# A change to a kernel

A Trainium2 kernel in Tile for eight cores. Each change is traced through the code before it is run; then its result is given, and at the end why.

## The inputs

From the reference program:

~~~python
kernel_name = 'mk_xattn_ffn_d1_seqx_r4_647808'
~~~

The reference program's inputs, by name, type and shape, before any split over the cores:

~~~text
x: bfloat16 [64, 128, 256]
ctx_1024: bfloat16 [64, 128, 256]
L0_xattn_igate_w: bfloat16 [8, 768]
L0_xattn_igate_b: bfloat16 [8]
L0_xattn_fgate_w: bfloat16 [8, 768]
L0_xattn_fgate_b: bfloat16 [8]
L0_xattn_ln_scale: bfloat16 [256]
L0_ffn_w1: bfloat16 [1024, 256]
L0_ffn_conv_w: bfloat16 [1024, 1, 3]
L0_ffn_conv_b: bfloat16 [1024]
L0_ffn_w2: bfloat16 [256, 1024]
~~~

## The kernel

This version passes the check below.

~~~python
import math
import ml_dtypes
import numpy as np
from concourse import bass, mybir
from concourse.libnrt import PhysicalAddress
from concourse.replica_groups import get_dma_mask_from_physical, logical_to_physical_core_id
AX = ("core_a", "core_b", "hbm")
BF = mybir.dt.bfloat16
F32 = mybir.dt.float32
F16 = mybir.dt.float16
I16 = mybir.dt.int16
ALU = mybir.AluOpType
ACT = mybir.ActivationFunctionType
AXL = mybir.AxisListType
ET = mybir.EngineType
NB = 8
GB = 4
FB = 2
NP = NB // FB
NH = 8
DH = 32
D = 256
HID = 1024
MAGIC = 1536.0
def input_shard_spec():
    return {"x": (AX, None, None), "ctx_1024": (AX, None, None)}
def _merge(*gens):
    todo = []
    for order, chunks in enumerate(gens):
        for i, c in enumerate(chunks):
            todo.append(((i + 0.5) / len(chunks), order, c))
    for _, _, c in sorted(todo, key=lambda t: (t[0], t[1])):
        c()
def kernel(tc, ins, outs):
    nc = tc.nc
    V, S, G, T = nc.vector, nc.scalar, nc.gpsimd, nc.tensor
    x, ctx, out = ins["x"], ins["ctx_1024"], outs[0]
    bf = ml_dtypes.bfloat16
    r = np.arange(128)
    head = np.array([4 * (n % 2) + 2 * (n // 4) + (n // 2) % 2 for n in range(NH)])
    maskh = (r[:, None] % 8 == head[None, :]).astype(np.float32)
    negm = np.where(r[:, None] <= r[None, :], 0.0, -1e30)
    cls = (r // 8) % 4
    sel = np.stack([cls == 3, cls < 2, (cls == 2) * 1.0 - (cls == 3) * 1.0, cls == 1, (cls > 1) * -1.0, (cls == 0) * 1.0 - (cls == 1) * 1.0], 1)
    c_all = nc.inline_tensor(np.concatenate([
        np.concatenate([np.eye(128), maskh, negm], 1).astype(bf),
        np.concatenate([np.eye(128), sel], 1).astype(np.float32).view(bf),
        np.eye(128).astype(np.float16).view(bf)], 1))
    cpool = tc.tile_pool(name="const", bufs=1)
    wpool = tc.tile_pool(name="work", bufs=2)
    ppool = tc.tile_pool(name="psum", bufs=2, space=bass.MemoryType.PSUM)
    dpool = tc.tile_pool(name="dram", bufs=1, space=bass.MemoryType.DRAM)
    with cpool as cp, wpool as wp, ppool as pp, dpool as dp:
        def aux(shape, dt, name):
            return pp.tile(shape, dt, name=name, tag="aux", bufs=2)
        cst = cp.tile([128, 660], BF, name="cst")
        idb, mskh, neg = cst[:, 0:128], cst[:, 128:136], cst[:, 136:264]
        cft = cst[:, 264:532].bitcast(F32)
        idh = cst[:, 532:660].bitcast(F16)
        idf = cft[:, 0:128]
        alp, bet, gam, alp2, bet2, gam2 = (cft[:, 128 + i:129 + i] for i in range(6))
        xa = [cp.tile([128, n, D], BF, name=f"xa{i}") for i, n in enumerate((FB, FB, 2 * FB))]
        ca = [cp.tile([128, n, D], BF, name=f"ca{i}") for i, n in enumerate((FB, FB, 2 * FB))]
        xs = [xa[0][:], xa[1][:], xa[2][:, 0:FB], xa[2][:, FB:2 * FB]]
        cx = [ca[0][:], ca[1][:], ca[2][:, 0:FB], ca[2][:, FB:2 * FB]]
        xr = x[:, :, :].rearrange("b p d -> p b d")
        cr = ctx[:, :, :].rearrange("b p d -> p b d")
        wgr = cp.tile([64, 768], BF, name="wgr")
        gbr = cp.tile([128, 2], BF, name="gbr")
        w1s = cp.tile([128, 8, D], BF, name="w1s")
        w2s = cp.tile([128, 2, HID], BF, name="w2s")
        cbb = cp.tile([128, 8], BF, name="cbb")
        lnb = cp.tile([128, D], BF, name="lnb")
        cwd = dp.tile([3, HID], BF, name="cwd")
        cwb = cp.tile([128, 3, HID], BF, name="cwb")
        ld = nc.sync.dma_start
        def load(i, lo, hi):
            ld(out=xa[i][:], in_=xr[:, lo:hi])
            ld(out=ca[i][:], in_=cr[:, lo:hi])
        load(0, 0, FB)
        ld(out=cst[:], in_=c_all[:, :])
        for i, nm in enumerate(("igate", "fgate")):
            src = ins[f"L0_xattn_{nm}_w"][:, :].unsqueeze(0).to_broadcast([4, 8, 768])
            ld(out=wgr[32 * i:32 * i + 32, :], in_=src)
        load(1, FB, 2 * FB)
        for i, nm in enumerate(("igate", "fgate")):
            src = ins[f"L0_xattn_{nm}_b"][:].rearrange("(o n u) -> o n u", o=1, u=1).to_broadcast([16, 8, 1])
            ld(out=gbr[:, i:i + 1], in_=src)
        ld(out=w1s[:], in_=ins["L0_ffn_w1"][:, :].rearrange("(m p) d -> p m d", p=128))
        ld(out=cwd[:], in_=ins["L0_ffn_conv_w"][:, :, :].rearrange("h o j -> (o j) h"))
        load(2, 2 * FB, 4 * FB)
        ld(out=lnb[:], in_=ins["L0_xattn_ln_scale"][:].rearrange("(o n) -> o n", o=1).to_broadcast([128, D]))
        ld(out=cwb[:].rearrange("p j h -> p (j h)"), in_=cwd[:].rearrange("j h -> (j h)").rearrange("(o n) -> o n", o=1).to_broadcast([128, 3 * HID]))
        ld(out=cbb[:], in_=ins["L0_ffn_conv_b"][:].rearrange("(m p) -> p m", p=128))
        ld(out=w2s[:], in_=ins["L0_ffn_w2"][:, :].rearrange("(m p) d -> p m d", p=128))
        S.preload_act_table_set("natural_log_exp_and_others")
        ones = cp.tile([128, 128], BF, name="ones")
        G.memset(ones[:], 1.0)
        onesf = cp.tile([128, 128], F32, name="onesf")
        G.memset(onesf[:], 1.0)
        mhalf = cp.tile([128, 2], F32, name="mhalf")
        G.memset(mhalf[:], -0.5)
        lnc = cp.tile([128, 1], F32, name="lnc")
        G.memset(lnc[:], 0.5 * math.log(DH))
        epsc = cp.tile([128, 1], F32, name="epsc")
        G.memset(epsc[:], 1e-5)
        mag = cp.tile([128, 1], F32, name="mag")
        G.memset(mag[:], -MAGIC)
        vaug = [cp.tile([128, FB, NH, DH + 2], BF, name=f"vaug{g}") for g in range(NP)]
        for t in vaug:
            G.memset(t[:, :, :, DH:DH + 1], 1.0)
            G.memset(t[:, :, :, DH + 1:DH + 2], -1.0)
        xqTs = [cp.tile([128, 2, FB, 130], BF, name=f"xqT{g}") for g in range(2)]
        for t in xqTs:
            G.memset(t[:, :, :, 0:1], 0.0)
            G.memset(t[:, :, :, 129:130], 0.0)
        cbf = cp.tile([128, 8], F32, name="cbf")
        wg = cp.tile([128, 6, 64], BF, name="wg")
        gbf = cp.tile([128, 2], F32, name="gbf")
        def gate_weights():
            pw = aux([128, 6, 64], BF, "pw")
            for k in range(6):
                T.transpose(pw[:, k], wgr[:, k * 128:(k + 1) * 128], idb[0:64, 0:64])
            S.copy(wg[:], pw[:])
        qT = [cp.tile([128, FB, 2, 128], BF, name=f"qT{g}") for g in range(NP)]
        kT = [cp.tile([128, FB, 2, 128], BF, name=f"kT{g}") for g in range(NP)]
        lnq = {}
        def ln1(g):
            h = {}
            def ctxt():
                pt = pp.tile([128, FB, 2, 128], BF, name="pt", tag="mm")
                for f in range(FB):
                    for k in range(2):
                        T.transpose(pt[:, f, k], cx[g][:, f, k * 128:(k + 1) * 128], idb)
                S.copy(kT[g][:], pt[:])
            def stats():
                mv = wp.tile([128, FB, 2], F32, name="mv1")
                st = wp.tile([128, FB, 6], F32, name="st1")
                for f in range(FB):
                    V.bn_stats(st[:, f], xs[g][:, f])
                for f in range(FB):
                    V.bn_aggr(mv[:, f], st[:, f])
                rs = wp.tile([128, FB], F32, name="rs1")
                if g < 2:
                    S.activation(rs[:], mv[:, :, 1], ACT.Ln, bias=epsc[:])
                    S.activation(rs[:], rs[:], ACT.Exp, scale=-0.5)
                else:
                    G.tensor_scalar(rs[:], mv[:, :, 1], 1e-5, 0.0, op0=ALU.add, op1=ALU.add)
                    G.tensor_tensor(rs[:], rs[:], mhalf[:], op=ALU.pow)
                h["mv"], h["rs"] = mv, rs
            def apply():
                q = wp.tile([128, FB, D], BF, name="q")
                for f in range(FB):
                    V.tensor_scalar(q[:, f], xs[g][:, f], h["mv"][:, f, 0:1], h["rs"][:, f:f + 1], op0=ALU.subtract, op1=ALU.mult)
                h["q"] = q
            def trans():
                q = h["q"]
                pt = pp.tile([128, FB, 2, 128], BF, name="pt", tag="mm")
                for f in range(FB):
                    for k in range(2):
                        T.transpose(pt[:, f, k], q[:, f, k * 128:(k + 1) * 128], idb)
                S.copy(qT[g][:], pt[:])
            def va():
                G.tensor_copy(vaug[g][:, :, :, 0:DH], cx[g].rearrange("p f (h e) -> p f h e", h=NH))
            return [ctxt, stats, apply, trans, va]
        Dm = [cp.tile([128, 2, 2, FB, 256], BF, name=f"Dm{g}") for g in range(NP)]
        en = [cp.tile([128, GB, NH], F32, name=f"en{g}") for g in range(2)]
        def gates(g):
            h = {}
            def c0():
                if g == 0:
                    V.tensor_copy(gbf[:], gbr[:])
                pz = aux([128, 2, 128], F32, "pz")
                for ty in (1, 0):
                    for k in range(6):
                        for bb in range(GB):
                            T.matmul(pz[32 * bb:32 * bb + 32, ty], lhsT=wg[:, k, 32 * ty:32 * ty + 32], rhs=(qT if k < 2 else kT)[g * 2 + bb // FB][:, bb % FB, k % 2], start=(k == 0), stop=(k == 5))
                ab = wp.tile([128, 128], F32, name="ab")
                S.activation(ab[:], pz[:, 1], ACT.Abs, bias=gbf[:, 1:2])
                S.activation(ab[:], ab[:], ACT.Exp, scale=-1.0)
                S.activation(ab[:], ab[:], ACT.Ln, bias=1.0)
                z0 = wp.tile([128, 128], F32, name="z0")
                V.tensor_scalar(z0[:], pz[:, 1], gbf[:, 1:2], 0.0, op0=ALU.add, op1=ALU.min)
                h.update(pz=pz, ab=ab, z0=z0)
            def c0b():
                pz, ab, z0 = h["pz"], h["ab"], h["z0"]
                cs = wp.tile([128, 128], F32, name="cs")
                V.tensor_tensor_scan(cs[:], z0[:], ab[:], 0.0, op0=ALU.add, op1=ALU.subtract)
                a = wp.tile([128, 128], F32, name="a")
                V.scalar_tensor_tensor(a[:], pz[:, 0], gbf[:, 0:1], cs[:], op0=ALU.add, op1=ALU.subtract)
                h.update(cs=cs, a=a)
            def c1():
                cs, a = h["cs"], h["a"]
                Mt = wp.tile([128, 128], F32, name="Mt")
                V.tensor_tensor_scan(Mt[:], a[:], a[:], -3.0e38, op0=ALU.max, op1=ALU.max)
                at = wp.tile([128, 128], F32, name="at")
                S.activation(at[:], a[:], ACT.Identity, scale=alp2, bias=bet2)
                mt = wp.tile([128, 128], F32, name="mt")
                S.activation(mt[:], Mt[:], ACT.Identity, scale=alp, bias=bet)
                Mh = wp.tile([128, 128], BF, name="Mh")
                V.tensor_copy(Mh[:], Mt[:])
                ah = wp.tile([128, 128], BF, name="ah")
                V.tensor_copy(ah[:], a[:])
                Rb = wp.tile([128, 1, 128], BF, name="Rb")
                V.scalar_tensor_tensor(Rb[:, 0], Mh[:], gam, mt[:], op0=ALU.mult, op1=ALU.add)
                Rms = []
                for hf in range(2):
                    Rm = wp.tile([128, NH // 2, 128], BF, name=f"Rm{hf}")
                    V.tensor_tensor(Rm[:], Rb[:].to_broadcast([128, 4, 128]), mskh[:, 4 * hf:4 * hf + 4].unsqueeze(2).to_broadcast([128, 4, 128]), op=ALU.mult)
                    Rms.append(Rm)
                Lb = wp.tile([128, 128], BF, name="Lb")
                V.scalar_tensor_tensor(Lb[:], ah[:], gam2, at[:], op0=ALU.mult, op1=ALU.add)
                V.tensor_tensor(cs[:], cs[:], Mt[:], op=ALU.add)
                h.update(Rm=Rms, Lb=Lb)
            def c3():
                pm = aux([128, GB, NH], F32, "pm")
                T.matmul(pm[:], lhsT=h["cs"][:], rhs=idf.rearrange("p (b c h) -> p b c h", b=GB, c=4)[:, :, 0], start=True, stop=True)
                S.activation(en[g][:], pm[:], ACT.Exp, scale=-1.0, bias=lnc[:])
                G.tensor_scalar(en[g][:], en[g][:], 1e-6 * math.sqrt(DH), 0.0, op0=ALU.add, op1=ALU.add)
            def dm(u, hf):
                def run():
                    for f in range(FB):
                        pd = pp.tile([128, 512], F32, name="pd", tag="mm")
                        p0 = 32 * (2 * u + f)
                        T.matmul(pd[:], lhsT=idb, rhs=neg.unsqueeze(1).to_broadcast([128, 4, 128]), start=True, stop=False)
                        T.matmul(pd[:], lhsT=h["Lb"][p0:p0 + 32], rhs=h["Rm"][hf][p0:p0 + 32], start=False, stop=True)
                        S.activation(Dm[g * 2 + u][:, hf, :, f], pd[:].rearrange("p (i s) -> p i s", i=2), ACT.Exp)
                return run
            return [c0, c0b, c1, dm(0, 0), dm(0, 1), c3, dm(1, 0), dm(1, 1)]
        mw, wts = {}, {}
        W1 = cp.tile([128, 2, 3, HID], BF, name="W1")
        W2 = cp.tile([128, 8, D], BF, name="W2")
        def wmean(nm, w, u):
            def run():
                if u == 0:
                    mw[nm] = cp.tile([128, 2], F32, name=f"sa{nm}")
                junk = wp.tile([128, 1024], BF, name="junk", bufs=1)
                S.activation(junk[:], w[:].rearrange("p m d -> p (m d)")[:, 1024 * u:1024 * u + 1024], ACT.Abs, accum_out=mw[nm][:, u:u + 1])
            return run
        def wscale(nm):
            def run():
                sa = mw[nm]
                ps = aux([128, 1], F32, "ps")
                for u in range(2):
                    T.matmul(ps[:], lhsT=onesf[:], rhs=sa[:, u:u + 1], start=(u == 0), stop=(u == 1))
                m_ = cp.tile([128, 1], F32, name=f"mw{nm}")
                V.tensor_scalar(m_[:], ps[:], 1.0 / (HID * D), 1e-5, op0=ALU.mult, op1=ALU.max)
                mr = cp.tile([128, 1], F32, name=f"mr{nm}")
                V.reciprocal(mr[:], m_[:])
                mw[nm] = (m_, mr)
            return run
        def wtern(nm, w):
            def run():
                wt = cp.tile([128, 2048], F16, name=f"wt{nm}")
                V.tensor_scalar(wt[:], w[:].rearrange("p m d -> p (m d)"), mw[nm][1][:], MAGIC, op0=ALU.mult, op1=ALU.add)
                V.tensor_scalar(wt[:], wt[:], MAGIC - 1.0, MAGIC + 1.0, op0=ALU.max, op1=ALU.min)
                wts[nm] = wt
            return run
        w1T = cp.tile([128, 2, HID], BF, name="w1T")
        def w1trans(k):
            def run():
                wt = wts["1"][:].rearrange("p (m d) -> p m d", m=8)
                pt = pp.tile([128, 8, 128], F16, name="ptw", tag="mm")
                for m in range(8):
                    T.transpose(pt[:, m], wt[:, m, k * 128:(k + 1) * 128], idh)
                S.activation(w1T[:, k], pt[:].rearrange("p m h -> p (m h)"), ACT.Identity, bias=mag[:])
            return run
        def w1fold(k, j):
            def run():
                eng = G if j == 2 else V
                eng.tensor_tensor(W1[:, k, j], w1T[:, k], cwb[:, j], op=ALU.mult)
            return run
        def w2trans(half):
            def run():
                wt = wts["2"][:].rearrange("p (m d) -> p m d", m=2)
                pt = pp.tile([128, 4, 2, 128], F16, name="ptv", tag="mm")
                for kk in range(4):
                    k = half * 4 + kk
                    for m in range(2):
                        T.transpose(pt[:, kk, m], wt[:, m, k * 128:(k + 1) * 128], idh)
                S.activation(W2[:, half * 4:(half + 1) * 4], pt[:].rearrange("p k m d -> p k (m d)"), ACT.Identity, bias=mag[:])
            return run
        ys = [cp.tile([128, FB, D], BF, name=f"ys{g}") for g in range(NP)]
        x2s, mxs = {}, {}
        def attn(g, fast=False):
            h = {}
            def qkm(hf):
                def run():
                    pq = pp.tile([128, 2, FB, 2, 128], F32, name="pq", tag="qk")
                    for f in range(FB):
                        for j in range(2):
                            for i2 in range(2):
                                p0 = 32 * (2 * hf + i2)
                                T.matmul(pq[:, i2, f, j], lhsT=kT[g][p0:p0 + 32, f, j], rhs=qT[g][p0:p0 + 32, f, j], start=True, stop=True)
                    h[hf] = pq
                return run
            def cm(hf):
                def run():
                    if hf == 0:
                        h["C"] = wp.tile([128, 2, 2, FB, 256], BF, name="C")
                    V.tensor_tensor(h["C"][:, hf].rearrange("p i f s -> p i (f s)"), h[hf][:].rearrange("p i f j s -> p i (f j s)"), Dm[g][:, hf].rearrange("p i f s -> p i (f s)"), op=ALU.mult)
                return run
            def num(f):
                def run():
                    pn = aux([128, NH, DH + 2], F32, "pn")
                    for n in range(NH):
                        i, j = n % 4, n // 4
                        T.matmul(pn[:, n], lhsT=h["C"][:, i // 2, i % 2, f, j * 128:(j + 1) * 128], rhs=vaug[g][:, f, n], start=True, stop=True)
                    h["pn", f] = pn
                return run
            def norm():
                b = g * FB
                eps = 1e-6 * math.sqrt(DH)
                den = wp.tile([128, FB, NH, 1], F32, name="den")
                hS = wp.tile([128, FB, NH, DH], F32, name="hS")
                h["hS"] = hS
                for sg in range(2):
                    for f in range(FB):
                        other = en[b // GB][:, b % GB + f] if sg == 0 else den[:, f, :, 0]
                        V.scalar_tensor_tensor(den[:, f, :, 0], h["pn", f][:, :, DH + sg], eps, other, op0=ALU.add, op1=ALU.max)
                V.reciprocal(den[:], den[:])
                if fast:
                    for f in range(FB):
                        V.tensor_tensor(hS[:, f], h["pn", f][:, :, 0:DH], den[:, f].to_broadcast([128, NH, DH]), op=ALU.mult)
                    return
                sh = wp.tile([128, 2, FB], F32, name="sh")
                h["sh"] = sh
                junk = wp.tile([128, D], BF, name="junk2")
                for f in range(FB):
                    V.tensor_tensor_reduce(hS[:, f], h["pn", f][:, :, 0:DH], den[:, f].to_broadcast([128, NH, DH]), 1.0, 0.0, ALU.mult, ALU.add, sh[:, 0, f:f + 1])
                    S.activation(junk[:], hS[:, f].rearrange("p h e -> p (h e)"), ACT.Square, accum_out=sh[:, 1, f:f + 1])
            def stat():
                h["r"], h["nmr"] = moments(h["sh"], True)
            def apply():
                t = wp.tile([128, FB, D], F32, name="t1")
                for f in range(FB):
                    S.activation(t[:, f], h["hS"][:, f].rearrange("p h e -> p (h e)"), ACT.Identity, scale=h["r"][:, f:f + 1], bias=h["nmr"][:, f:f + 1])
                    G.tensor_tensor(t[:, f], t[:, f], lnb[:], op=ALU.mult)
                h["t"] = t
            def resid():
                x2 = wp.tile([128, FB, D], F32, name="x2", bufs=4)
                mx = wp.tile([128, 2, FB], F32, name="mx")
                junk = wp.tile([128, D], BF, name="junk2")
                for f in range(FB):
                    V.tensor_tensor_reduce(x2[:, f], h["t"][:, f], xs[g][:, f], 1.0, 0.0, ALU.add, ALU.add, mx[:, 0, f:f + 1])
                    S.activation(junk[:], x2[:, f], ACT.Square, accum_out=mx[:, 1, f:f + 1])
                x2s[g], mxs[g] = x2, mx
            def fstat():
                h["mv"], h["r"] = bn_moments([h["hS"][:, f].rearrange("p h e -> p (h e)") for f in range(FB)])
            def fapply():
                t = wp.tile([128, FB, D], F32, name="t1")
                for f in range(FB):
                    V.scalar_tensor_tensor(t[:, f], h["hS"][:, f].rearrange("p h e -> p (h e)"), h["mv"][:, f, 0:1], lnb[:], op0=ALU.subtract, op1=ALU.mult)
                h["t"] = t
            def fresid():
                x2 = wp.tile([128, FB, D], F32, name="x2", bufs=4)
                for f in range(FB):
                    V.scalar_tensor_tensor(x2[:, f], h["t"][:, f], h["r"][:, f:f + 1], xs[g][:, f], op0=ALU.mult, op1=ALU.add)
                x2s[g] = x2
            head = [qkm(0), cm(0), qkm(1), cm(1), num(0), num(1), norm]
            return head + ([fstat, fapply, fresid] if fast else [stat, apply, resid])
        def bn_moments(rows):
            mv = wp.tile([128, FB, 2], F32, name="mv2")
            rr = wp.tile([128, FB], F32, name="rr2")
            st = wp.tile([128, FB, 6], F32, name="st2")
            for f in range(FB):
                V.bn_stats(st[:, f], rows[f])
            for f in range(FB):
                V.bn_aggr(mv[:, f], st[:, f])
            S.activation(rr[:], mv[:, :, 1], ACT.Ln, bias=epsc[:])
            S.activation(rr[:], rr[:], ACT.Exp, scale=-0.5)
            return mv, rr
        def moments(s, full):
            nm = wp.tile([128, FB], F32, name="nm_")
            v = wp.tile([128, FB], F32, name="v_")
            q = wp.tile([128, FB], F32, name="q_")
            V.tensor_scalar(nm[:], s[:, 0], -1.0 / D, 0.0, op0=ALU.mult, op1=ALU.add)
            V.tensor_scalar(v[:], s[:, 1], 1.0 / D, 1e-5, op0=ALU.mult, op1=ALU.add)
            V.tensor_tensor(q[:], nm[:], nm[:], op=ALU.mult)
            V.tensor_tensor(v[:], v[:], q[:], op=ALU.subtract)
            rr = wp.tile([128, FB], F32, name="r_")
            G.tensor_tensor(rr[:], v[:], mhalf[:], op=ALU.pow)
            if full:
                V.tensor_tensor(nm[:], nm[:], rr[:], op=ALU.mult)
            return rr, nm
        def quant(g, fast=False):
            h = {}
            def c0():
                c = wp.tile([128, FB, D], F32, name="c")
                h["am"] = wp.tile([128, FB], F32, name="amx")
                if fast:
                    mv, h["r"] = bn_moments([x2s[g][:, f] for f in range(FB)])
                    for f in range(FB):
                        V.tensor_scalar(c[:, f], x2s[g][:, f], mv[:, f, 0:1], None, op0=ALU.subtract)
                else:
                    h["r"], nm = moments(mxs[g], False)
                    for f in range(FB):
                        S.activation(c[:, f], x2s[g][:, f], ACT.Identity, bias=nm[:, f:f + 1])
                V.tensor_reduce(h["am"][:], c[:], axis=AXL.X, op=ALU.max, apply_absolute_value=True)
                h["c"] = c
            def c1():
                rr = h["r"]
                d = wp.tile([128, 3, FB], F32, name="d_")
                V.tensor_tensor(d[:, 0], h["am"][:], rr[:], op=ALU.mult)
                V.tensor_scalar(d[:, 0], d[:, 0], 1e-5, 1.0 / 127.0, op0=ALU.max, op1=ALU.mult)
                V.reciprocal(d[:, 1], d[:, 0])
                V.tensor_tensor(d[:, 1], d[:, 1], rr[:], op=ALU.mult)
                V.tensor_scalar(d[:, 2], d[:, 0], mw["1"][0][:], None, op0=ALU.mult)
                h["d"] = d
            def c2():
                d = h["d"]
                ch = wp.tile([128, FB, D], F16, name="ch")
                xq = wp.tile([128, FB, D], BF, name="xq")
                for f in range(FB):
                    V.tensor_scalar(ch[:, f], h["c"][:, f], d[:, 1, f:f + 1], MAGIC, op0=ALU.mult, op1=ALU.add)
                    (V if fast else G).tensor_scalar(xq[:, f], ch[:, f], -MAGIC, d[:, 2, f:f + 1], op0=ALU.add, op1=ALU.mult)
                h["xq"] = xq
            def c3():
                pt = aux([128, 2, FB, 128], BF, "ptq")
                for f in range(FB):
                    for k in range(2):
                        T.transpose(pt[:, k, f], h["xq"][:, f, k * 128:(k + 1) * 128], idb)
                S.copy(xqTs[g % 2][:, :, :, 1:129], pt[:])
            return [c0, c1, c2, c3]
        hss, bufd = {}, {}
        def ffn1(g, fs=(0, 1)):
            lo, hi = fs[0], fs[-1] + 1
            n = (hi - lo) * 128
            def tile(m):
                def run():
                    if m == 0 and lo == 0:
                        hss[g] = wp.tile([128, 8, FB * 128], BF, name="hs")
                    ph = pp.tile([128, n], F32, name="ph", tag="mm")
                    i = 0
                    for j in range(3):
                        for k in range(2):
                            T.matmul(ph[:], lhsT=W1[:, k, j, m * 128:(m + 1) * 128], rhs=xqTs[g % 2][:, k, lo:hi, j:j + 128], start=(i == 0), stop=(i == 5))
                            i += 1
                    S.activation(hss[g][:, m, lo * 128:hi * 128], ph[:], ACT.Silu, bias=cbf[:, m:m + 1])
                return run
            return [tile(m) for m in range(8)]
        def ffn2(g, fs=(0, 1)):
            h = {}
            lo, nf = fs[0], len(fs)
            n = nf * 128
            tail = nf == 1
            def buf(name, k, dt, bufs):
                if lo == 0:
                    bufd[name] = wp.tile([128, k, FB * 128], dt, name=name, bufs=bufs)
                return bufd[name][:, :, lo * 128:lo * 128 + n]
            def c0():
                hs = hss[g][:, :, lo * 128:lo * 128 + n]
                ha = buf("ha", 8, I16, 1)
                for u in range(2):
                    V.tensor_scalar(ha[:, 4 * u:4 * u + 4], hs[:, 4 * u:4 * u + 4].bitcast(I16), 0x7FFF, None, op0=ALU.bitwise_and)
                h["hb"] = ha.bitcast(BF)
            def c1():
                hb = h["hb"]
                f1 = buf("f1", 4, BF, 1)
                V.tensor_tensor(f1, hb[:, 0:4], hb[:, 4:8], op=ALU.max)
                V.tensor_tensor(f1[:, 0:2], f1[:, 0:2], f1[:, 2:4], op=ALU.max)
                f3 = wp.tile([128, nf, 128], BF, name=f"f3{n}")
                V.tensor_tensor(f3[:].rearrange("p f t -> p (f t)"), f1[:, 0], f1[:, 1], op=ALU.max)
                pf = aux([128, nf, 128], BF, "pf")
                for f in range(nf):
                    T.transpose(pf[:, f], f3[:, f], idb)
                h["pf"] = pf
            def c2():
                am = wp.tile([128, nf], F32, name=f"am2{n}")
                V.tensor_reduce(am[:], h["pf"][:], axis=AXL.X, op=ALU.max)
                V.tensor_scalar(am[:], am[:], 1e-5, 1.0 / 127.0, op0=ALU.max, op1=ALU.mult)
                sb = wp.tile([128, nf, 1], BF, name=f"sb{n}")
                with nc.allow_low_precision(reason="bf16 quantisation scale, the same one dequantises"):
                    V.reciprocal(sb[:, :, 0], am[:])
                dg = wp.tile([128, nf, 128], BF, name=f"dg{n}")
                (V if tail else G).tensor_tensor(dg[:], idb.unsqueeze(1).to_broadcast([128, nf, 128]), sb[:].to_broadcast([128, nf, 128]), op=ALU.mult)
                iv = wp.tile([128, nf], F32, name=f"iv{n}")
                V.reciprocal(iv[:], sb[:, :, 0])
                V.tensor_scalar(iv[:], iv[:], mw["2"][0][:], None, op0=ALU.mult)
                pb = aux([128, n], F32, "pb")
                T.matmul(pb[:], lhsT=ones[:], rhs=dg[:].rearrange("p f t -> p (f t)"), start=True, stop=True)
                sbc = wp.tile([128, 1, n], BF, name=f"sbc{n}")
                S.copy(sbc[:, 0], pb[:])
                h.update(iv=iv, sbc=sbc)
            def c3():
                hi = buf("hi", 8, I16, 1)
                hq = buf("hq", 8, BF, 2)
                for u in range(2):
                    sl = slice(4 * u, 4 * u + 4)
                    V.tensor_tensor(hi[:, sl], hss[g][:, sl, lo * 128:lo * 128 + n], h["sbc"][:].to_broadcast([128, 4, n]), op=ALU.mult)
                    if tail:
                        V.tensor_copy(hq[:, sl], hi[:, sl])
                    elif u == 0:
                        G.tensor_copy(hq[:, sl], hi[:, sl])
                    else:
                        S.copy(hq[:, sl], hi[:, sl])
                h["hq"] = hq
            def mm2(f):
                def run():
                    py = aux([128, D], F32, "py")
                    for k in range(8):
                        kk = k if tail else (k + 4) % 8
                        T.matmul(py[:], lhsT=h["hq"][:, kk, f * 128:(f + 1) * 128], rhs=W2[:, kk], start=(k == 0), stop=(k == 7))
                    if tail:
                        V.scalar_tensor_tensor(ys[g][:, lo + f], py[:], h["iv"][:, f:f + 1], x2s[g][:, lo + f], op0=ALU.mult, op1=ALU.add)
                    else:
                        yt = wp.tile([128, D], F32, name="yt")
                        S.activation(yt[:], py[:], ACT.Copy, scale=h["iv"][:, f:f + 1])
                        G.tensor_tensor(ys[g][:, f], yt[:], x2s[g][:, f], op=ALU.add)
                    if f == nf - 1:
                        b0 = g * FB + lo
                        nc.sync.dma_start(out=out[b0:b0 + nf].rearrange("b p d -> p b d"), in_=ys[g][:, lo:lo + nf])
                return run
            return [c0, c1, c2, c3] + [mm2(f) for f in range(nf)]
        pieces = [(0, 0, 2), (1, 0, 2), (2, 0, 2), (3, 0, 1), (3, 1, 2)]
        every = [cp.tile([128, 8, hi - lo, D], BF, name=f"every{g}{lo}") for g, lo, hi in pieces]
        with tc.collective(replica_groups=[list(range(8))], shared_outs=[e[:] for e in every], sems=len(pieces)) as cc:
            def gather(i):
                def run():
                    g, lo, hi = pieces[i]
                    for arm in tc.SwitchCoreId([ET.Pool, ET.SP], n=128):
                        rank = arm.logical % 8
                        root = logical_to_physical_core_id(arm.logical - rank, arm.node_id_4)
                        if rank == 0:
                            if i == 0:
                                cc.wait_entry_barrier(synchronizes=[e[:] for e in every])
                            n = sum(bin(get_dma_mask_from_physical(logical_to_physical_core_id(arm.logical + s, arm.node_id_4), root)).count("1") for s in range(1, 8))
                            cc.wait_inc(cc.sems[i], n, acquire=[every[i][:]])
                            for s in range(1, 8):
                                b0 = s * NB + g * FB
                                nc.sync.dma_start(out=out[b0 + lo:b0 + hi].rearrange("b p d -> p b d"), in_=every[i][:, s])
                        else:
                            pa = PhysicalAddress.from_phys(root, node_id=arm.node_id_4)
                            mask = get_dma_mask_from_physical(arm.pa.phys, root)
                            cc.remote_dma(every[i][:, rank], ys[g][:, lo:hi], remote_sem=cc.sems[i], pid=pa.pnc, routing_id=pa.rid, dma_engine_mask=mask)
                return run
            L, G0, G1 = [ln1(g) for g in range(NP)], gates(0), gates(1)
            A0, Q0 = attn(0, True), quant(0, True)
            w1f = [w1fold(k, j) for j in range(3) for k in range(2)]
            with tc.manual_schedule():
                for c in (L[0][0], gate_weights, L[0][1], L[0][2], L[1][0], L[0][3], L[1][1], L[1][2], L[1][3], L[0][4], L[1][4],
                          G0[0], wmean("1", w1s, 0), G0[1], G0[2], L[2][0], L[3][0], L[2][1], L[3][1],
                          G0[3], A0[0], G0[4], A0[2], wmean("1", w1s, 1), G0[5], A0[1], A0[3], L[2][2], L[3][2], wscale("1"),
                          L[2][3], L[3][3], A0[4], A0[5], wtern("1", w1s), A0[6], w1trans(0), w1trans(1), A0[7], G1[0],
                          A0[8], L[2][4], w1f[4], G1[1], A0[9], G1[2], Q0[0], w1f[0], Q0[1], w1f[1], Q0[2], w1f[5], L[3][4], Q0[3],
                          w1f[2], w1f[3], G0[6], G0[7], G1[3], G1[4], G1[5], G1[6], G1[7]):
                    c()
                V.tensor_copy(cbf[:], cbb[:])
            _merge([wmean("2", w2s, 0), wmean("2", w2s, 1), wscale("2"), wtern("2", w2s), w2trans(0), w2trans(1)], attn(1))
            _merge(ffn1(0), quant(1), attn(2))
            _merge(ffn1(1), ffn2(0) + [gather(0)], quant(2), attn(3))
            _merge(ffn1(2), ffn2(1) + [gather(1)], quant(3))
            _merge(ffn1(3, (0,)) + ffn1(3, (1,)), ffn2(2) + [gather(2)])
            _merge(ffn2(3, (0,)) + [gather(3)])
            _merge(ffn2(3, (1,)) + [gather(4)])
~~~

## The check

Each version is built for the chip and then run in the instruction-level simulator with its race detector on. The run must end, and the outputs must be finite and agree with the reference within bounds. A version can fail by a data race, a semaphore race, a deadlock, NaN or inf, wrong values, a read of memory that it has not written, or a refusal by the build. The simulator fills memory that was never written with NaN and refuses most reads of bytes that still belong to an earlier tile. Tile gives a tile its slot at its first write; tiles of one tag take their slots in the order in which the code first writes them, while other ready work may be reordered; a deadlock over slots is found when the kernel is built. The race detector takes semaphore waits and drains, with what follows from them, as order. Queue order serves between TensorE's matmuls and transposes, except in the row-tile case below; on another engine it does not order a compute instruction's write after an earlier compute instruction's read, whatever the distance. It also counts as data races, when nothing orders them, two engines on one PSUM bank and 32-partition quadrant, reads included; two matmuls from different row tiles of one tiling mode into one bank and quadrant; and two Pool instructions in which different Q7 cores both read or both write the same 16 partitions, the cores being counted from each operand's start partition. A wait on an engine's compute instruction covers its earlier compute instructions. Most reads of SBUF or PSUM bytes last written under another tensor's name are refused, padding included.

## Change 1, to the kernel above

~~~diff
--- before.py
+++ after.py
@@ -219,11 +219,13 @@
                 G.tensor_scalar(en[g][:], en[g][:], 1e-6 * math.sqrt(DH), 0.0, op0=ALU.add, op1=ALU.add)
             def dm(u, hf):
                 def run():
-                    for f in range(FB):
-                        pd = pp.tile([128, 512], F32, name="pd", tag="mm")
+                    pds = [pp.tile([128, 512], F32, name="pd", tag="mm") for _ in range(FB)]
+                    for pd in pds:
+                        T.matmul(pd[:], lhsT=idb, rhs=neg.unsqueeze(1).to_broadcast([128, 4, 128]), start=True, stop=False)
+                    for f, pd in enumerate(pds):
                         p0 = 32 * (2 * u + f)
-                        T.matmul(pd[:], lhsT=idb, rhs=neg.unsqueeze(1).to_broadcast([128, 4, 128]), start=True, stop=False)
                         T.matmul(pd[:], lhsT=h["Lb"][p0:p0 + 32], rhs=h["Rm"][hf][p0:p0 + 32], start=False, stop=True)
+                    for f, pd in enumerate(pds):
                         S.activation(Dm[g * 2 + u][:, hf, :, f], pd[:].rearrange("p (i s) -> p i s", i=2), ACT.Exp)
                 return run
             return [c0, c0b, c1, dm(0, 0), dm(0, 1), c3, dm(1, 0), dm(1, 1)]
@@ -540,10 +542,10 @@
             with tc.manual_schedule():
                 for c in (L[0][0], gate_weights, L[0][1], L[0][2], L[1][0], L[0][3], L[1][1], L[1][2], L[1][3], L[0][4], L[1][4],
                           G0[0], wmean("1", w1s, 0), G0[1], G0[2], L[2][0], L[3][0], L[2][1], L[3][1],
-                          G0[3], A0[0], G0[4], A0[2], wmean("1", w1s, 1), G0[5], A0[1], A0[3], L[2][2], L[3][2], wscale("1"),
-                          L[2][3], L[3][3], A0[4], A0[5], wtern("1", w1s), A0[6], w1trans(0), w1trans(1), A0[7], G1[0],
-                          A0[8], L[2][4], w1f[4], G1[1], A0[9], G1[2], Q0[0], w1f[0], Q0[1], w1f[1], Q0[2], w1f[5], L[3][4], Q0[3],
-                          w1f[2], w1f[3], G0[6], G0[7], G1[3], G1[4], G1[5], G1[6], G1[7]):
+                          G0[3], A0[0], G0[4], A0[2], wmean("1", w1s, 1), G0[5], A0[1], L[2][2], L[3][2], A0[3], L[2][3], L[3][3], wscale("1"),
+                          A0[4], A0[5], wtern("1", w1s), G1[0], A0[6], w1trans(0), w1trans(1), A0[7], G1[1], G0[6],
+                          A0[8], L[2][4], w1f[4], G1[2], A0[9], G0[7], Q0[0], w1f[0], G1[3], Q0[1], w1f[1], G1[4], Q0[2], w1f[5], L[3][4], G1[5], Q0[3],
+                          w1f[2], w1f[3], G1[6], G1[7]):
                     c()
                 V.tensor_copy(cbf[:], cbb[:])
             _merge([wmean("2", w2s, 0), wmean("2", w2s, 1), wscale("2"), wtern("2", w2s), w2trans(0), w2trans(1)], attn(1))
~~~

### Trace

1. The diff in order.
- Hunk 1, `dm`: two "pd" tiles (tag "mm", PSUM, one 2 KiB bank each) are made up front. Two mask matmuls follow, then two 32-row matmuls, then two `Exp` reads into `Dm[g * 2 + u][:, hf, :, f]`.
- Hunk 2a: `A0[3]` moves after `L[2][2], L[3][2]`; `wscale("1")` moves after `L[2][3], L[3][3]`. Touches V order, tag "aux" (`ps`) and tag "mm" (`pt`).
- Hunk 2b: `G1[0]` moves from after `A0[7]` to between `wtern` and `A0[6]`. Touches tag "aux" (`pz`).
- Hunk 2c: `G1[1]`, `G0[6]`, `G1[2]`, `G0[7]` and `G1[3]` to `G1[5]` are spread among A0 and Q0. Touches "mm", "aux", and work tags `Lb`, `Rm0`, `Rm1`, `cs`.

2. Hunk 1, slots. PSUM tags: "qk" holds 2 × 4 KiB = 4 banks, "mm" 2 banks, "aux" 2 banks, 8 in all. Can two simultaneous `pd` tiles fit "mm"? The list makes FB = 2 tiles, and first writes come in order pd0, pd1. Every earlier "mm" user (`pt`, `ptw`, the previous `pd` pair) has its only reader, an `S.copy` or `S.activation`, inside its own chunk, ahead in the code. For dm(0,0) the older tiles are two `pt` from `trans`, already copied out. For dm(0,1), pd0 waits on the first `Exp` of dm(0,0) and pd1 on the second. For dm(1,1) the same holds. No later instruction is needed; the slots close.

3. Hunk 1, accumulation and row tiles. Does the second mask matmul with `start=True` clear the first group's bits? The Trainium skill's PSUM page confines the clear to the bank holding the output, and pd0 and pd1 lie in different banks. The row-tile matmul for u=0 takes p0 = 0 into pd0 and p0 = 32 into pd1: different banks, so the different-row-tile conflict does not arise. Within one bank the full-array mask matmul is followed by one 32-row matmul, issued in TensorE order. The next u writes the bank only after the `Exp` read, which itself waited for the 32-row matmul. The indices `f` and `p0` agree with the old loop, so the values are unchanged.

4. Hunk 2a. `wscale("1")` reads `mw["1"]`, filled by the two `wmean` chunks, both earlier. `A0[4]` needs both halves of C: `A0[1]` and `A0[3]` still precede it. Work tag "q" has two slots: `L[2][2]` and `L[3][2]` take both, the q of groups 0 and 1 having been read in `L[0][3]` and `L[1][3]`. `ps` is written and read inside one chunk. These moves close.

5. Hunk 2b, data. `G1[0]` reads `qT[2]`, `qT[3]`, `kT[2]`, `kT[3]`. They are written by `L[2][3]`, `L[3][3]`, `L[2][0]`, `L[3][0]`, all ahead. `wg` and `gbf` come from `gate_weights` and `G0[0]`. Data is ready.

6. Hunk 2b, slots. Who holds "aux" when `pz` is first written? `return pp.tile(shape, dt, name=name, tag="aux", bufs=2)` gives two slots. Sequence: `wscale` writes and reads `ps`, which is then free. `A0[4]` is `num(0)`: `pn` in one slot. `A0[5]` is `num(1)`: `pn` in the other. Their readers are only in `norm`, `A0[6]`: `V.scalar_tensor_tensor(den[:, f, :, 0], h["pn", f][:, :, DH + sg], ...)` and `V.tensor_tensor(hS[:, f], h["pn", f][:, :, 0:DH], ...)`. `wtern` takes no aux. Then `G1[0]` asks for `pz`, a third live aux tile, before `A0[6]`. In the old order `A0[6]` stood ahead of `G1[0]`, so both were free.

7. Does the slot come free anyway? `pz`'s first matmul needs `pn` of f=0 released, that is the VectorE reads of `norm`. `G1[0]` itself places on VectorE `V.tensor_scalar(z0[:], pz[:, 1], ...)`, which in the written order precedes every VectorE line of `norm`. So in that order: z0 waits for the pz matmuls, these wait for the release of `pn`, the release waits for `norm` on VectorE, and `norm` stands behind z0. The PSUM page states strict FIFO for VectorE, so a queue in this order cannot pass z0. That is a cycle.

8. Could scheduling break the cycle? Elsewhere the passing code has the same shape: in the merge with attn(3), `num(1)` has key 0.55, ffn2(0)'s `mm2(0)` has 4.5/7 = 0.643 with a `py` aux tile, and `norm` has 0.65. There `py` is a third aux request ahead of `norm`, and ready work may be reordered, so `norm` can go first. The list changed here, however, is traced inside `with tc.manual_schedule():`. Its implementation is not printed; by name, the order written is kept. The old list in that block never asked for a slot whose release came later: pw, pz, pm, ps, pn pair, norm, pz, pm, ptq. If the block holds the written order, no slot is ever found for `pz`.

9. Hunk 2c, briefly. After `G1[1]`, `pz` is done. `G0[6]` and `G0[7]` read G0's `Lb`/`Rm` while `G1[2]` writes second instances; the tags have two slots, so both live together. `G1[5]` uses `pm` and `Q0[3]` uses `ptq`, each written and read inside its chunk. `Dm[1]` from `G0[6]`, `G0[7]` and `en[1]` from `G1[5]` precede attn(1) and attn(2). No further fault.

10. Weighing. The `dm` rewrite and most moves close by slot counts and banks. The single serious finding is step 6: three live tiles on a two-slot tag, the third requested before the readers of the first two, inside the block meant to keep written order. That cycle is met at build, before any data is touched. The remaining doubt is whether the block still lets `norm` go ahead of `z0`. The forecast is a slot deadlock.

Verdict before the run: it deadlocks (chance of passing: 13 in 100).

### Result

The version deadlocked.

~~~text
concourse.bass_interp.DeadlockException: Deadlock detected!
Tile pz_462 (needed by I-463, InstMatmult from kernel.py::177) is waiting for a slot of tag 'aux' of pool 'psum' (bufs=2); all of that tag's slots are held by pn_441, pn_450.
Tile pq_787 (needed by I-788, InstMatmult from kernel.py::296) is waiting for a slot of tag 'qk' of pool 'psum' (bufs=2); all of that tag's slots are held by pq_678, pq_694.
If the tiles on a line above must be live at the same time, raise bufs= for their tag or give some of them another tag.
Core 0, ins I-464, InstMatmult from kernel.py::177 deadlocked waiting for instruction I-463, InstMatmult from kernel.py::177 to start in instruction I-464
Core 0, ins I-465, InstMatmult from kernel.py::177 deadlocked waiting for instruction I-464, InstMatmult from kernel.py::177 to start in instruction I-465
Core 0, ins I-467, InstMatmult from kernel.py::177 deadlocked waiting for instruction I-465, InstMatmult from kernels/tile_own_a
~~~

## Trying a fix

Steps 6 to 8 found this fault: `pn_441` and `pn_450` hold both "aux" slots while `pz_462`, needed by I-463, waits for a slot. The `pq_787` line likely follows from stalled VectorE. A repair must place `G1[0]` after `A0[6]`, whose `norm` releases both `pn` tiles.

~~~diff
--- before.py
+++ after.py
@@ -544,5 +544,5 @@
                           G0[0], wmean("1", w1s, 0), G0[1], G0[2], L[2][0], L[3][0], L[2][1], L[3][1],
                           G0[3], A0[0], G0[4], A0[2], wmean("1", w1s, 1), G0[5], A0[1], L[2][2], L[3][2], A0[3], L[2][3], L[3][3], wscale("1"),
-                          A0[4], A0[5], wtern("1", w1s), G1[0], A0[6], w1trans(0), w1trans(1), A0[7], G1[1], G0[6],
+                          A0[4], A0[5], wtern("1", w1s), A0[6], G1[0], w1trans(0), w1trans(1), A0[7], G1[1], G0[6],
                           A0[8], L[2][4], w1f[4], G1[2], A0[9], G0[7], Q0[0], w1f[0], G1[3], Q0[1], w1f[1], G1[4], Q0[2], w1f[5], L[3][4], G1[5], Q0[3],
                           w1f[2], w1f[3], G1[6], G1[7]):
~~~

With `norm` written first, both `pn` tiles have all their readers ahead of `pz`. Until `G1[1]` reads `pz` only the `w1trans` chunks use PSUM, under tag "mm". Later `pm` and `ptq` are read inside their chunks, and `Lb`, `Rm0` and `Rm1` have two instances on two slots. The paired `pd` tiles fill "mm" but are read in their own chunk. The risk left is a second fault in the regrouped `dm` or the later merges, and it looks small. Chance of passing: 90 in 100.

The patched version passed the check.

The run confirms the forecast: with `A0[6], G1[0]` the version passes, though it was not run on a chip. The patch cures the fault for the check. It gives up only the early place of `G1[0]`; the paired `pd` tiles and the other moves stay. The words "A repair must place" are too strong: with `G1[0]` and `G1[1]` both ahead of `A0[4]`, `pz` would be read before the `pn` pair needs both slots, which no run tested. They passed together, so no run tested the `dm` hunk alone. That `pq_787` stood behind stalled VectorE work remains likely, a guess about queue contents.

## Why change 1 failed

The rule that decides the case: of the tiles that hold a tag's slots, at least one must have no last reader that stands, in an engine's order or through data, behind work that needs the tile which waits for a slot. Here `norm` stood on VectorE behind `z0`, which reads `pz`, and `pz` needed a slot that only `norm` releases. Slots are given at the first write, and `tag="aux", bufs=2` leaves none for a third tile. Before the change `A0[6]` stood ahead of `G1[0]`, so both `pn` tiles had been read.

On a chip. The build stops while the instructions are being ordered, so no program exists and nothing reaches a chip.

The trace in hindsight. The trace's forecast of a slot deadlock was right. Steps 6 and 7 decided it, and both hold.

Step 2 is false in "two `pt` from `trans`": before `G0[3]` the latest "mm" tiles come from `L[2][0]` and `L[3][0]`, which are `ctxt`. Their `S.copy` is also inside the chunk, so the slots still close.

Step 8 is false in "norm, pz, pm, ptq": in the old list `Q0[3]` precedes `G1[5]`, so the order is `pz`, `ptq`, `pm`.

Step 8 is also false in "the same shape". In the merge with attn(3) `py` is a third request too, but `mm2(0)` of `ffn2(0)` puts nothing on VectorE: `py` is read by `S.activation`. So `norm`'s readers of `pn`, all on VectorE, do not stand behind a reader of `py` there, and no cycle arises even in the written order.

Step 8 also rested on a guess about the unprinted block, "by name, the order written is kept". The results agree with it: `norm` did not get past `z0` in the failing version, and the patched version, which exchanges only `G1[0]` and `A0[6]`, passed.

To carry over. When chunks are reordered inside a manually scheduled block, count the live tiles of each slot-limited tag at every first write, and, where the old tiles hold all its slots, check that the last readers of at least one of them do not wait, through queue order or data, for work on the new tile. Placing those readers earlier in the list is enough for that.
